# A change to a kernel

A Trainium2 kernel in raw Bass. Each change is traced through the code before it is run; then its result is given, and at the end why.

## The inputs

The reference program's inputs, by name, type and shape:

~~~text
L0_attn_hidden_states: float32 [1, 1024, 512]
L0_attn_wq: float32 [512, 512]
L0_attn_bq: float32 [512]
L0_attn_wk: float32 [512, 512]
L0_attn_bk: float32 [512]
L0_attn_wv: float32 [512, 512]
L0_attn_bv: float32 [512]
L0_attn_wl: float32 [512, 512]
L0_attn_bl: float32 [512]
L0_ffn_gate: float32 [8, 16]
L0_ffn_kernel: float32 [512, 512]
L0_ffn_bias: float32 [512]
L0_ffn_lora_A: float32 [16, 32, 512]
L0_ffn_lora_B: float32 [16, 512, 32]
L0_ffn_lora_A_shared: float32 [32, 512]
L0_ffn_lora_B_shared: float32 [512, 32]
L0_c: float32 [1, 512]
L0_wmod: float32 [512, 3072]
~~~

## The kernel

This version passes the check below. Parts that the changes do not touch are left out, as marked.

~~~python
from contextlib import ExitStack
from concourse import mybir
F32 = mybir.dt.float32
F32R = mybir.dt.float32r
ALU = mybir.AluOpType
ACT = mybir.ActivationFunctionType
AX_X = mybir.AxisListType.X
AX_XY = mybir.AxisListType.XY
P = 128
BANKS = 8
BANK = 512
EPS = 1e-5
# ... lines 13 to 16 left out
def bank_plan(NB, IC, NSH, NCT):
    def half(k, n):
        return range(k * n, (k + 1) * n)
    uses = [("mod_attn", 0, "v")]
    uses += [("h_t", i, "a") for i in half(0, IC)]
# ... lines 22 to 46 stand in the diff
        uses += [("ax", j, "v"), ("out", j, "v")]
        if j == 0:
            uses += [("ctx_t", i, "v") for i in half(1, NCT)]
    uses += [("out", NB, "v")]
    return uses
def adaln_block(nc, x, wq, bq, wk, bk, wv, bv, gate, kern, bias, lora_a, lora_b, lora_as, lora_bs, cond, wmod, out):
    tokens, hid = x.shape[1], x.shape[2]
    lora_n, rank = lora_a.shape[0], lora_a.shape[1]
    D = 16
    H = hid // D
    NB = tokens // P
    IC = hid // P
    HALF = 2
    SLOT = 4
    NBH = NB // HALF
    SIDE = 2
    STACK = 2
    QUAD = SIDE * STACK
    HT = tokens // HALF
    NG2 = HT // (SLOT * QUAD)
    GP = SIDE * NG2
    GB = BANK // (SLOT * H)
    NSH = NG2 // GB
    NCH = NSH // 2
    CH = 2 * BANK
    RCH = CH // H
    NCT = D // 4
    SCALE = float(D) ** -0.5
    W = IC * hid
    NH = IC * HT
    XN_ACT = range(NBH // 2, NBH)
    XN_DVE = NB - len(XN_ACT)
    QCOLS = SLOT * H * GP // 4
    assert NB == 8 and IC == 4 and H == 32 and gate.shape[0] == NB and lora_n * rank == hid and rank == 32
    NG = P // rank
    uses = bank_plan(NB, IC, NSH, NCT)
    parts = out_parts(NB, hid)
    use_no = {(s, i): u for u, (s, i, _) in enumerate(uses)}
    with ExitStack() as ctx:
        def sb(name, cols, dt=F32):
            return ctx.enter_context(nc.sbuf_tensor(name, [P, cols], dt))
        def sem(name):
            return ctx.enter_context(nc.semaphore(name))
# ... lines 90 to 92 left out
        def at(name, kb, cols, dt=F32):
            return nc.alloc_sbuf_tensor_at(name, [P, cols], dt, offset=area + kb * KB)[:]
# ... lines 95 to 97 left out
        wq_nat_r = at("wq_nat", 40, W)
        wv_nat_r = at("wv_nat", 48, W)
        h_full = at("h_full", 56, NH)
        diag = [at("diag0", 0, SLOT * H * GP), at("diag1", 32, SLOT * H * GP)]
        xn2_r = at("xn2", 0, NH)
# ... lines 103 to 131 stand in the diff
        gb_bc = sb("gb_bc", hid)
        bs_nat_r = sb("bs_nat", IC * rank)
        ident = sb("ident", P)
# ... lines 135 to 138 left out
        gate_col = sb("gate_col", IC * NB)
# ... lines 140 to 152 left out
        def chunked(reg):
            return reg.rearrange("p (c n) -> p c n", c=IC)
        xn = [t.rearrange("p (j n) -> p j n", j=NBH) for t in x_r]
        xr = [t.rearrange("p (j n) -> p j n", j=NBH) for t in xres_r]
# ... lines 157 to 167 left out
        v_q = [t.rearrange("p (q n) -> p q n", q=QUAD) for t in v_st]
        diag_s = [t.rearrange("p (s n) -> p s n", s=SLOT) for t in diag]
# ... lines 170 to 179 left out
        h2F = h2_full.rearrange("p (j c t) -> p j c t", j=NBH, c=IC)
        gmix = gmix_r[:].rearrange("p (c n) -> p c n", c=IC)
        la_nat, lb_nat = chunked(la_nat_r), chunked(lb_nat_r)
        as_nat = ga_bc
        b_tail = ga_bc
# ... lines 185 to 193 stand in the diff
        dve_chain = sem("dve_chain")
        pool_chain = sem("pool_chain")
        cond_in = sem("cond_in")
# ... lines 197 to 199 left out
        x_in = [sem(f"x_in{j}") for j in range(NB)]
# ... lines 201 to 204 left out
        gate_in = sem("gate_in")
        kern_in = sem("kern_in")
# ... lines 207 to 210 left out
        k_diag_in = [sem(f"k_diag_in{k}") for k in range(HALF)]
        v_diag_in = [sem(f"v_diag_in{k}") for k in range(HALF)]
        q_diag_in = [sem(f"q_diag_in{k}") for k in range(HALF)]
        b_tail_in = sem("b_tail_in")
        b_eff_in = [sem(f"b_eff_in{b}") for b in range(NB)]
        out_sent = sem("out_sent")
        ident_made = sem("ident_made")
        diag_zero = sem("diag_zero")
# ... lines 219 to 222 left out
        h_split = sem("h_split")
        silu_ready = sem("silu_ready")
        mod_summed = sem("mod_summed")
        kern_hi_made = sem("kern_hi_made")
        kern_split = sem("kern_split")
        h2_begun = sem("h2_begun")
        h2_hi_made = sem("h2_hi_made")
        h2_split = sem("h2_split")
        bias_scaled = sem("bias_scaled")
        biased = sem("biased")
# ... lines 233 to 238 stand in the diff
        exp_c = sem("exp_c")
        var_ready = sem("var_ready")
        std_ready = sem("std_ready")
        xn_ready = sem("xn_ready")
# ... lines 243 to 253 left out
        masks_made = sem("masks_made")
        kern_scaled = sem("kern_scaled")
        tail_scaled = sem("tail_scaled")
# ... lines 257 to 263 stand in the diff
        def written(stage, i):
            return use_no[stage, i] + 1
        def emptied(stage, i):
            u = use_no[stage, i]
            who = uses[u][2]
            return (dve_emptied if who == "v" else act_emptied), sum(1 for w in uses[:u + 1] if w[2] == who)
        block = ctx.enter_context(nc.Block())
        @block.sync
        def _(sp):
            sp.dma_start(silu[:, 0:IC], cond[0].rearrange("(c p) -> p c", p=P),
# ... lines 274 to 283 stand in the diff
                sp.dma_start(wm_attn[:, c, :], wm[:, c, 0:2 * hid]).then_inc(wm_attn_in[c], 16)
            for c in range(IC):
                sp.dma_start(wk_nat[:, c, :],
                             wk.rearrange("(h c d) n -> c d h n", c=IC, d=D)[c]).then_inc(wk_in, 16)
            for c in range(IC):
                sp.dma_start(wq_nat[:, c, :],
                             wq.rearrange("(h c d) n -> c d h n", c=IC, d=D)[c]).then_inc(wq_in, 16)
            for j in range(NBH, NB):
                load_x(j)
            for n, bias_row in enumerate((bk, bq)):
                for c in range(IC):
                    sp.dma_start(b_col[:, n * IC + c:n * IC + c + 1],
                                 bias_row.rearrange("(h c d) -> c d h", c=IC, d=D)[c],
                                 allow_slow_non_contiguous=True).then_inc(b_col_in, 16)
            sp.dma_start(b_col[:, 2 * IC:3 * IC], bv.rearrange("(p c) -> p c", c=IC),
                         allow_slow_non_contiguous=True).then_inc(b_col_in, 16)
            sp.dma_start(wv_nat, wv.rearrange("(p c) n -> p c n", c=IC)).then_inc(wv_in, 16)
# ... lines 301 to 306 stand in the diff
                        sp.dma_start(dst(s, a), rows[:, s, a, :]).then_inc(done, 16)
            def k_to_diagonal(k):
                sp.wait_ge(diag_zero, SLOT * (k + 1))
                sp.wait_ge(*emptied("k", (k + 1) * IC - 1))
                to_diagonal(k_sa[k], lambda s, a: diag_s[k][row(s, a):row(s, a) + D, s, :], k_diag_in[k])
            def q_to_diagonal(k):
                sp.wait_ge(q2_zero, STACK)
                sp.wait_ge(*emptied("q", (k + 1) * IC - 1))
                to_diagonal(q_sa[k], lambda s, a: q2_a[row(s, a):row(s, a) + D, a, :], q_diag_in[k])
            def v_to_diagonal(k):
                sp.wait_ge(psum_written, written("scores", (k + 1) * NSH - 1))
                sp.wait_ge(*emptied("v", (k + 1) * IC - 1))
# ... lines 319 to 368 stand in the diff
                sp.dma_start(orow[:, j, cols], xr[j // NBH][:, j % NBH, cols]).then_inc(out_sent, 16)
            sp.wait_ge(out_sent, 16 * len(parts))
        @block.gpsimd
        def _(pool):
# ... lines 373 to 379 left out
            def take_lo(k):
                for i in range(IC):
                    c = slice(i * BANK, (i + 1) * BANK)
# ... lines 383 to 398 stand in the diff
                                    gate_col[:].unsqueeze(2).to_broadcast([P, IC * NB, rank]),
                                    rank_mask[:].unsqueeze(1).to_broadcast([P, IC * NB, rank]),
                                    ALU.mult).then_inc(gmix_made, 1)
            def shift_rows(c):
                pool.wait_ge(max_ready, c + 1)
                rows = s_rows[c // NCH][:, c % NCH]
                nc.gpsimd.tensor_tensor(rows, rows,
                                        rmax[:, c % 2 * RCH:(c % 2 + 1) * RCH].unsqueeze(2).to_broadcast([P, RCH, H]),
                                        ALU.subtract).then_inc(shifted, 1)
            def normalise_rows(c):
                pool.wait_ge(inv_ready, c + 1)
                rows = s_rows[c // NCH][:, c % NCH]
                nc.gpsimd.tensor_tensor(rows, rows,
                                        rinv[:, c % 2 * RCH:(c % 2 + 1) * RCH].unsqueeze(2).to_broadcast([P, RCH, H]),
                                        ALU.mult).then_inc(normed, 1)
            def gate_ctx(s, n):
                pool.wait_ge(*emptied("ctx", s + n - 1))
                part = ctx_q[:, :, s % NSH * GB:(s % NSH + n) * GB, :]
                nc.gpsimd.tensor_tensor(part, part,
                                        ga_col[:].unsqueeze(1).unsqueeze(1).to_broadcast([P, QUAD, n * GB, D]),
                                        ALU.mult).then_inc(ctx_gated, 1)
# ... lines 420 to 426 left out
            nc.gpsimd.tensor_tensor(bias_bc[:], bias_bc[:], gb_bc[:], ALU.mult).then_inc(bias_scaled, 1)
            pool.wait_ge(kern_in, 16)
            nc.gpsimd.tensor_tensor(chunked(kern_nat), chunked(kern_nat),
# ... lines 430 to 464 stand in the diff
        @block.scalar
        def _(act):
            def empty(stage, i, dst, src=None):
                act.wait_ge(psum_written, written(stage, i))
                nc.scalar.activation(dst, bank(stage, i) if src is None else src, ACT.Copy).then_inc(act_emptied, 1)
            act.wait_ge(cond_in, 16)
            nc.scalar.activation(silu[:, IC:2 * IC], silu[:, 0:IC], ACT.Exp, scale=-1.0).then_inc(exp_c, 1)
            def take_hi(stage, i, hi):
                act.wait_ge(psum_written, written(stage, i))
                nc.scalar.activation(hi[:, i * BANK:(i + 1) * BANK], bank(stage, i), ACT.Copy).then_inc(w_hi_made, 1)
            def deviations(k, j0, j1):
                act.wait_ge(var_ready, k + 1)
                nc.scalar.activation(std[:, j0:j1], mv[:].rearrange("p (j s) -> p j s", s=2)[:, j0:j1, 1],
                                     ACT.Sqrt).then_inc(std_ready, 1)
            def h_t(i):
                act.wait_ge(psum_written, written("h_t", i))
                nc.scalar.activation(h_full[:, i % IC * BANK:(i % IC + 1) * BANK], bank("h_t", i), ACT.Identity,
                                     bias=modc[:, i % IC:i % IC + 1],
                                     scale=modc[:, IC + i % IC:IC + i % IC + 1]).then_inc(act_emptied, 1)
            def h_high_part(i):
                act.wait_ge(*emptied("h_t", i))
                c = slice(i % IC * BANK, (i % IC + 1) * BANK)
                nc.scalar.activation(hT_hi[i // IC][:, c], h_full[:, c], ACT.Copy).then_inc(h_hi_made, 1)
            def project(stage, i, dst, n):
                act.wait_ge(psum_written, written(stage, i))
                c = i % IC
                src = bank(stage, i)
                if stage == "q":
                    src = src.rearrange("p (n g) -> p n g", g=GP)
                nc.scalar.activation(dst[i // IC][:, c], src, ACT.Identity,
                                     bias=b_col[:, n * IC + c:n * IC + c + 1]).then_inc(act_emptied, 1)
            def project_v(i):
                act.wait_ge(psum_written, written("v", i))
                c = i % IC
                nc.scalar.activation(v_n[i // IC][:, c],
                                     bank("v", i).rearrange("p (s q g) -> p s q g", s=SLOT, q=QUAD), ACT.Identity,
                                     bias=b_col[:, 2 * IC + c:2 * IC + c + 1]).then_inc(act_emptied, 1)
# ... lines 502 to 506 left out
            act.wait_ge(*emptied("mod_attn", 0))
            h_t(0)
            h_high_part(0)
            for i in range(1, IC):
# ... lines 511 to 536 stand in the diff
                for s in (2 * c, 2 * c + 1):
                    n = s % NSH
                    empty("scores", s, sreg[c // NCH][:, n * BANK:(n + 1) * BANK])
# ... lines 540 to 544 left out
            for c in range(NCH):
                scores(c)
                if c:
                    exp_chunk(c - 1)
            project("q", IC, q_n, 1)
# ... lines 550 to 556 stand in the diff
                n = s % NSH
                nc.scalar.activation(ctx_w[:, :, n * GB * D:(n + 1) * GB * D],
                                     bank("ctx", s).rearrange("p (u q n) -> p u q n", u=2, q=QUAD)[:, 0],
                                     ACT.Copy, scale=half_mask[:, 0:1]).then_inc(ctx_low, 1)
            for c in range(NCH, 2 * NCH):
# ... lines 562 to 570 stand in the diff
                                 bank("as_t", 0)[:, 0:IC * rank].rearrange("p (c r) -> p c r", c=IC)
                                 .unsqueeze(2).to_broadcast([P, IC, NB, rank]), ACT.Copy).then_inc(act_emptied, 1)
            empty("bs_t", 0, b_tail[rank:2 * rank, :], bank("bs_t", 0)[0:rank, :])
            for i in range(IC):
                empty("b_t", i, b_t[:, i, :])
# ... lines 576 to 590 stand in the diff
                    act.wait_ge(psum_written, written("ax", j - NBH))
                    act.wait_ge(h2_split, j - NBH + 1)
                for c in range(IC):
                    ins = nc.scalar.activation(h2F[:, j % NBH, c, :], bank("h2_t", j)[:, c * P:(c + 1) * P],
                                               ACT.Identity, bias=modc[:, 2 * IC + c:2 * IC + c + 1],
                                               scale=modc[:, 3 * IC + c:3 * IC + c + 1])
                    if j == 0 and c < IC - 1:
                        ins.then_inc(h2_begun, 1)
                ins.then_inc(act_emptied, 1)
            def h2_high_part(j):
                act.wait_ge(*emptied("h2_t", j))
                if j >= NBH:
# ... lines 603 to 615 stand in the diff
                    h2_t(j + 1)
                if j >= 2:
                    act.wait_ge(psum_written, written("out", j - 2))
# ... lines 619 to 629 stand in the diff
        def _(dve):
            chain = [0]
            def link(ins):
                chain[0] += 1
                ins.then_inc(dve_chain, 1)
# ... lines 635 to 638 left out
            link(nc.vector.reciprocal(silu[:, 3 * IC:4 * IC], silu[:, 2 * IC:3 * IC]))
            nc.vector.tensor_tensor(silu[:, 2 * IC:3 * IC], silu[:, 0:IC], silu[:, 3 * IC:4 * IC],
                                    ALU.mult).then_inc(silu_ready, 1)
# ... lines 642 to 648 stand in the diff
                    ins = nc.vector.bn_aggr(mv_v[:, j, :], stats[:, 6 * j:6 * j + 6])
                link(ins)
                nc.vector.tensor_scalar(mv_v[:, j0:j1, 1], mv_v[:, j0:j1, 1], EPS, None, ALU.add).then_inc(var_ready, 1)
            def normalise(k, j0, j1, dst, x_v, by_act=range(0)):
                dve.wait_ge(std_ready, k + 1)
                link(nc.vector.reciprocal(rstd[:, j0:j1], std[:, j0:j1]))
                if by_act:
                    a = slice(by_act[0], by_act[-1] + 1)
                    nc.vector.scalar_tensor_tensor(out=shift[:], in0=mv_v[:, a, 0], scalar=-1.0, in1=rstd[:, a],
                                                   op0=ALU.mult, op1=ALU.mult).then_inc(shift_ready, 1)
                for j in range(j0, j1):
                    if j in by_act:
                        continue
                    nc.vector.tensor_scalar(dst(j), x_v[j // NBH][:, j % NBH, :], mv_v[:, j, 0:1], rstd[:, j:j + 1],
                                            ALU.subtract, ALU.mult).then_inc(xn_ready, 1)
# ... lines 664 to 745 left out
            def ctx_high_part(s):
                dve.wait_ge(ctx_low, s + 1)
                n = s % NSH
                dst = ctx_w[:, :, n * GB * D:(n + 1) * GB * D]
                nc.vector.scalar_tensor_tensor(
                    out=dst, in0=bank("ctx", s).rearrange("p (u q n) -> p u q n", u=2, q=QUAD)[:, 1],
                    scalar=half_mask[:, 1:2], in1=dst, op0=ALU.mult, op1=ALU.add).then_inc(dve_emptied, 1)
# ... lines 753 to 759 left out
            for c in range(NCH, 2 * NCH + 2):
                if c < 2 * NCH:
# ... lines 762 to 776 stand in the diff
                for i in range(NCT):
                    dve.wait_ge(psum_written, written("ctx_t", k * NCT + i))
                    dst = xr_ds[k][:, 4 * i:4 * i + 4]
                    nc.vector.tensor_tensor(dst, bank("ctx_t", k * NCT + i).rearrange("p (d s h) -> p d s h", d=4, h=H),
                                            dst, ALU.add).then_inc(dve_emptied, 1)
                dve.wait_ge(*emptied("ctx_t", (k + 1) * NCT - 1))
            def split_h2(j):
                c = slice(j % NBH * hid, (j % NBH + 1) * hid)
                dve.wait_ge(h2_hi_made, j + 1)
                nc.vector.tensor_tensor(h2_lo[:, c], h2_full[:, c], h2_hi[:, c].bitcast(F32),
                                        ALU.subtract).then_inc(h2_split, 1)
            def to_xn2(j):
# ... lines 789 to 804 stand in the diff
                nc.vector.tensor_tensor(ax_parts[2 * rank:4 * rank, c], bank("ax", j)[0:2 * rank, 0:P],
                                        ax_parts[0:2 * rank, c].bitcast(F32), ALU.subtract).then_inc(dve_emptied, 1)
# ... lines 807 to 810 left out
                if j in (1, 3):
                    dve.wait_ge(psum_written, written("h2_t", j))
                    normalise(4 + j // 2, j + 3, j + 5, to_xn2, xr)
                dve.wait_ge(biased, j + 1)
                for n, (_, cols) in enumerate(parts):
                    if parts[n][0] == j:
                        dve.wait_ge(psum_written, written("out", n))
# ... lines 818 to 824 left out
        def _(pe):
            def take(stage, i):
                u = use_no[stage, i]
                if u >= BANKS:
                    pe.wait_ge(*emptied(*uses[u - BANKS][0:2]))
                return bank(stage, i)
# ... lines 831 to 850 left out
            def project(stage, i, w_hi, w_lo):
                dst = take(stage, i)
                for c in range(IC):
                    ins = project_part(dst, i // IC, i % IC, c, w_hi, w_lo)
                ins.then_inc(psum_written, 1)
# ... lines 856 to 863 left out
            def h_t(k):
                for i in range(IC):
                    transposes("h_t", k * IC + i, [xn[k][:, j, i * P:(i + 1) * P] for j in range(NBH)])
# ... lines 867 to 871 left out
            pe.wait_ge(xn_ready, NBH - len(XN_ACT))
# ... lines 873 to 876 left out
            for c in range(IC):
# ... lines 878 to 880 left out
                pe.wait_ge(h_split, c + 1)
                pe.wait_ge(*emptied("wk_t", c))
                for o in range(IC):
# ... lines 884 to 889 stand in the diff
            pe.wait_ge(wv_in, 16)
# ... lines 891 to 901 stand in the diff
            pe.wait_ge(ones_made, 1)
            pe.wait_ge(wm_used, IC - 1)
            dst = take("mod_ffn", 0)
            for n in range(2 * IC):
                ins = nc.tensor.matmul(dst[:, n:n + 1], wm_sum[:, hid + n * P:hid + (n + 1) * P], ones[:, 0:1],
                                       start=True, stop=True)
            ins.then_inc(psum_written, 1)
# ... lines 909 to 912 left out
            def scores(k):
                pe.wait_ge(k_diag_in[k], 16 * SLOT * STACK)
                pe.wait_ge(q_diag_in[k], 16 * SLOT * STACK)
                for s in range(NSH):
                    dst = take("scores", k * NSH + s)
                    for n in range(GB):
                        for side in range(SIDE):
                            g = side * NG2 + s * GB + n
                            r = slice(side * STACK * H, (side + 1) * STACK * H)
                            ins = nc.tensor.matmul(dst[r, n * P:(n + 1) * P].rearrange("p (e c) -> p e c", c=IC),
                                                   q2_g[:, g], diag_k[k][:, g], start=True, stop=True)
                    ins.then_inc(psum_written, 1)
            def context(k):
                pe.wait_ge(v_diag_in[k], 16 * QUAD)
                for s in range(NSH):
                    if s % 2 == 0:
                        pe.wait_ge(turned, k * NCH + s // 2 + 1)
                    to = take("ctx", k * NSH + s).rearrange("p (u q g e c) -> p g u q e c", u=2, q=QUAD, g=GB, c=IC)
                    for n in range(GB):
                        g = s * GB + n
                        for y in range(2):
                            r = slice(y * 2 * H, (y + 1) * 2 * H)
                            ins = nc.tensor.matmul(to[r, n], pT_g[k][:, g, r], diag_v[k][:, g, 2 * y:2 * y + 2],
                                                   start=True, stop=True)
                    ins.then_inc(psum_written, 1)
# ... lines 938 to 946 stand in the diff
            transposes("bs_t", 0, [bs_nat[:, c, :] for c in range(IC)])
            pe.wait_ge(lb_in, 16 * IC)
            weight_t("b_t", lb_nat, range(IC))
            pe.wait_ge(la_in, 16)
            pe.wait_ge(gmix_made, 1)
            for i in range(IC):
                dst = take("a_eff", i)
                for c in range(IC):
                    ins = nc.tensor.matmul(dst[:, 0:NB * rank], la_nat[:, c, i * P:(i + 1) * P], gmix[:, c, :],
                                           start=(c == 0), stop=(c == IC - 1))
                ins.then_inc(psum_written, 1)
            def ctx_t(k):
                pe.wait_ge(ctx_gated, (k + 1) * NSH // 2)
# ... lines 960 to 965 stand in the diff
                transposes("h2_t", j, [xn2[:, j % NBH, c * P:(c + 1) * P] for c in range(IC)])
            def out_part(n, j, cols):
                dst = take("out", n)[:, 0:cols.stop - cols.start]
                for c in range(IC):
# ... lines 970 to 988 stand in the diff
                if 0 < j < NB - 1:
                    h2_t(j + 1)
                if j == 0:
                    pe.wait_ge(*emptied("a_eff", IC - 1))
                dst = take("ax", j)[0:2 * rank, 0:P]
                for c in range(IC):
                    if j == 0 and c < IC - 1:
                        pe.wait_ge(h2_begun, c + 1)
                    elif c == IC - 1 or c == 0:
                        pe.wait_ge(*emptied("h2_t", j))
                    ins = nc.tensor.matmul(dst, a_cat[:, c, j, :], h2F[:, j % NBH, c, :], start=(c == 0),
                                           stop=(c == IC - 1))
                ins.then_inc(psum_written, 1)
                if j == 0:
                    pe.wait_ge(kern_split, 1)
# ... lines 1004 to 1030 left out
~~~

## The check

Each version is built for the chip and then run in the instruction-level simulator with its race detector on. The run must end, and the outputs must be finite and agree with the reference within bounds. A version can fail by a data race, a semaphore race, a deadlock, NaN or inf, wrong values, a read of memory that it has not written, or a refusal by the build. The simulator fills memory that was never written with NaN and refuses most reads of bytes that still belong to an earlier tile.

## Change 1, to the kernel above

~~~diff
--- before.py
+++ after.py
@@ -22,25 +22,26 @@
     uses += [("wk_t", i, "v") for i in range(IC)]
     uses += [("k", i, "a") for i in half(0, IC)]
     uses += [("wq_t", i, "v") for i in range(IC)]
+    uses += [("h_t", i, "a") for i in half(1, IC)]
     uses += [("q", i, "a") for i in range(2)]
     uses += [("wv_t", i, "v") for i in range(IC)]
     uses += [("q", i, "a") for i in range(2, IC)]
-    uses += [("h_t", i, "a") for i in half(1, IC)]
-    uses += [("v", i, "a") for i in half(0, IC)]
     uses += [("k", i, "a") for i in range(IC, IC + 2)]
     uses += [("mod_ffn", 0, "v"), ("gate_attn", 0, "v"), ("gate_ffn", 0, "v")]
     uses += [("k", i, "a") for i in range(IC + 2, 2 * IC)]
     uses += [("scores", s, "a") for s in half(0, NSH)]
     uses += [("q", i, "a") for i in half(1, IC)]
+    uses += [("v", i, "a") for i in half(0, IC)]
+    uses += [("scores", s, "a") for s in half(1, NSH)]
     uses += [("v", i, "a") for i in half(1, IC)]
-    uses += [("scores", s, "a") for s in half(1, NSH)]
     uses += [("ctx", s, "v") for s in half(0, NSH)]
     uses += [("as_t", 0, "a"), ("bs_t", 0, "a")]
     uses += [("b_t", i, "a") for i in range(IC)]
     uses += [("a_eff", i, "a") for i in range(IC)]
     uses += [("ctx_t", i, "v") for i in half(0, NCT)]
+    uses += [("b_eff", 0, "a"), ("b_eff", 1, "a")]
     uses += [("ctx", s, "v") for s in half(1, NSH)]
-    uses += [("b_eff", 0, "a"), ("b_eff", 1, "a"), ("h2_t", 0, "a"), ("h2_t", 1, "a")]
+    uses += [("h2_t", 0, "a"), ("h2_t", 1, "a")]
     for j in range(NB):
         if 0 < j < NB - 1:
             uses += [("h2_t", j + 1, "a")]
@@ -103,29 +104,30 @@
         h2_full = at("h2_full", 8, NH)
         h2_hi = at("h2_hi", 16, NH, F32R)
         h2_lo = at("h2_lo", 24, NH, F32R)
-        b_hi_r = at("b_hi", 32, NB * hid, F32R)
-        b_lo_r = at("b_lo", 48, NB * hid, F32R)
+        b_lo_r = at("b_lo", 32, NB * hid, F32R)
         q2_r = at("q2", 64, STACK * H * GP)
         ctx_r = at("ctx_c", 64, NH)
         b_t_r = at("b_t", 72, W)
-        stage_k0, stage_v0, lb_nat_r = at("k0", 80, NH), at("v0", 80, NH), at("lb_nat", 80, W)
-        stage_q0, stage_k1, la_nat_r = at("q0", 88, NH), at("k1", 88, NH), at("la_nat", 88, W)
+        stage_k0, stage_k1, kern_nat = at("k0", 80, NH), at("k1", 80, NH), at("kern_nat", 80, W)
+        stage_q0, stage_v0, lb_nat_r = at("q0", 88, NH), at("v0", 88, NH), at("lb_nat", 88, W)
+        tail_hi, tail_lo = at("tail_hi", 88, hid, F32R), at("tail_lo", 90, hid, F32R)
+        b_raw_hi_r = at("b_raw_hi", 92, 2 * hid, F32R)
         wm_sum = at("wm_sum", 96, W)
         wm_next = at("wm_next", 104, W)
-        hT_hi = [at("hT_hi0", 112, NH, F32R), at("hT_hi1", 128, NH, F32R)]
-        hT_lo = [at("hT_lo0", 120, NH, F32R), at("hT_lo1", 136, NH, F32R)]
-        b_cat_r = at("b_cat", 96, NB * hid)
-        b_raw_r = at("b_raw", 116, 2 * hid)
-        kern_nat = at("kern_nat", 120, W)
-        kern_hi = at("kern_hi", 128, W, F32R)
-        kern_lo = at("kern_lo", 136, W, F32R)
-        wk_hi, wk_lo = at("wk_hi", 144, W, F32R), at("wk_lo", 152, W, F32R)
-        wq_hi, wq_lo = at("wq_hi", 160, W, F32R), at("wq_lo", 168, W, F32R)
+        wk_hi, wk_lo = at("wk_hi", 112, W, F32R), at("wk_lo", 120, W, F32R)
+        b_hi_r = at("b_hi", 96, NB * hid, F32R)
+        stage_q1, stage_v1 = at("q1", 120, NH), at("v1", 128, NH)
+        xres_r = [at("xres0", 120, NH), at("xres1", 128, NH)]
+        hT_hi = [at("hT_hi0", 128, NH, F32R), at("hT_hi1", 160, NH, F32R)]
+        hT_lo = [at("hT_lo0", 136, NH, F32R), at("hT_lo1", 168, NH, F32R)]
+        wq_hi, wq_lo = at("wq_hi", 144, W, F32R), at("wq_lo", 152, W, F32R)
         wv_hi, wv_lo = at("wv_hi", 176, W, F32R), at("wv_lo", 184, W, F32R)
-        stage_q1, stage_v1 = at("q1", 144, NH), at("v1", 152, NH)
-        xres_r = [at("xres0", 144, NH), at("xres1", 152, NH)]
+        b_raw_r, b_raw_lo_r = at("b_raw", 136, 2 * hid), at("b_raw_lo", 136, 2 * hid, F32R)
+        kern_hi = at("kern_hi", 160, W, F32R)
+        kern_lo = at("kern_lo", 168, W, F32R)
+        la_nat_r = at("la_nat", 176, W)
         a_cat_r = at("a_cat", 184, IC * NB * 2 * rank)
-        steps = [at("steps0", 96, (NCH + 1) * CH), at("steps1", 160, (NCH + 1) * CH)]
+        steps = [at("steps0", 96, (NCH + 1) * CH), at("steps1", 140, (NCH + 1) * CH)]
         gmix_r = sb("gmix", IC * NB // NG * P)
         b_col = sb("b_col", 3 * IC)
         ga_bc = sb("ga_bc", hid)
@@ -185,9 +187,8 @@
         bs_nat = bs_nat_r[:].rearrange("p (c r) -> p c r", c=IC)
         b_t = chunked(b_t_r)
         a_cat = a_cat_r.rearrange("p (c b r) -> p c b r", c=IC, b=NB)
-        b_cat, b_hi, b_lo = (t.rearrange("p (b o) -> p b o", b=NB)
-                             for t in (b_cat_r, b_hi_r, b_lo_r))
-        b_raw = b_raw_r.rearrange("p (q o) -> p q o", q=2)
+        b_hi, b_lo = (t.rearrange("p (b o) -> p b o", b=NB) for t in (b_hi_r, b_lo_r))
+        b_raw, b_raw_hi, b_raw_lo = (t.rearrange("p (q o) -> p q o", q=2) for t in (b_raw_r, b_raw_hi_r, b_raw_lo_r))
         psum_written = sem("psum_written")
         dve_emptied = sem("dve_emptied")
         act_emptied = sem("act_emptied")
@@ -233,6 +234,8 @@
         ax_hi_made = sem("ax_hi_made")
         b_hi_made = sem("b_hi_made")
         b_split = sem("b_split")
+        tail_hi_made = sem("tail_hi_made")
+        tail_split = sem("tail_split")
         ga_ready = sem("ga_ready")
         gates_ready = sem("gates_ready")
         x_again = [sem(f"x_again{k}") for k in range(HALF)]
@@ -257,7 +260,7 @@
         b_scaled = sem("b_scaled")
         ones_made = sem("ones_made")
         def row(s, a):
-            return (s * STACK + a) * D
+            return (s % 2 * SLOT + s // 2 * STACK + a) * D
         def bank(stage, i):
             b = use_no[stage, i] % BANKS
             return ps[:, b * BANK:(b + 1) * BANK]
@@ -274,10 +277,8 @@
                          allow_slow_non_contiguous=True).then_inc(cond_in, 16)
             wm = wmod.rearrange("(c p) n -> p c n", p=P)
             x_rows = x[0].rearrange("(j p) n -> p j n", p=P)
-            x_abg = x[0].rearrange("(j b a g) n -> j a b g n", b=SIDE, a=STACK, g=NG2)
             def load_x(j):
-                for a in range(STACK):
-                    sp.dma_start(xn[j // NBH][GP * a:GP * (a + 1), j % NBH, :], x_abg[j, a]).then_inc(x_in[j], 16)
+                sp.dma_start(xn[j // NBH][:, j % NBH, :], x_rows[:, j, :]).then_inc(x_in[j], 16)
             for j in range(NBH):
                 load_x(j)
             for c in range(IC):
@@ -301,6 +302,11 @@
             for c, dst in ((0, wm_sum), (1, wm_next)):
                 sp.dma_start(dst, wm[:, c, 2 * hid:6 * hid]).then_inc(wm_rest_in[c], 16)
             sp.dma_start(bs_nat, lora_bs.rearrange("(c p) r -> p c r", p=P)).then_inc(lsh_in, 16)
+            for n in range(NG):
+                for c in range(IC):
+                    sp.dma_start(gate_col[rank * n:rank * (n + 1), c * NB:(c + 1) * NB],
+                                 gate[:, NG * c + n].partition_broadcast(rank),
+                                 allow_slow_non_contiguous=True).then_inc(gate_in, 16)
             def to_diagonal(rows, dst, done):
                 for s in range(SLOT):
                     for a in range(STACK):
@@ -319,50 +325,53 @@
                 for b in range(SIDE):
                     for a in range(STACK):
                         q = b * STACK + a
-                        sp.dma_start(diag_s[k][H * q:H * (q + 1), q, :],
-                                     v_q[k][:, a * SIDE + b, :]).then_inc(v_diag_in[k], 16)
+                        t = a * SIDE + b
+                        sp.dma_start(diag_s[k][H * q:H * (q + 1), t, :], v_q[k][:, t, :]).then_inc(v_diag_in[k], 16)
             k_to_diagonal(0)
-            for n in range(NG):
-                for c in range(IC):
-                    sp.dma_start(gate_col[rank * n:rank * (n + 1), c * NB:(c + 1) * NB],
-                                 gate[:, NG * c + n].partition_broadcast(rank),
-                                 allow_slow_non_contiguous=True).then_inc(gate_in, 16)
             for c in (2, 3):
                 sp.wait_ge(wm_used, c - 1)
                 sp.dma_start(wm_next, wm[:, c, 2 * hid:6 * hid]).then_inc(wm_rest_in[c], 16)
-                if c == 2:
-                    q_to_diagonal(0)
+            q_to_diagonal(0)
             sp.dma_start(bias_bc[:], bias.partition_broadcast(P)).then_inc(bias_in, 16)
-            sp.wait_ge(psum_written, written("v", IC - 1))
-            sp.dma_start(chunked(kern_nat), kern.rearrange("(c p) n -> p c n", p=P)).then_inc(kern_in, 16)
+            k_to_diagonal(1)
             sp.wait_ge(ga_ready, 1)
             sp.dma_start(as_nat[0:rank, :], lora_as[:, :]).then_inc(lsh_in, 16)
-            k_to_diagonal(1)
+            sp.wait_ge(psum_written, written("scores", NSH - 1))
+            q_to_diagonal(1)
+            sp.wait_ge(k_diag_in[1], 16 * SLOT * STACK)
+            sp.dma_start(chunked(kern_nat), kern.rearrange("(c p) n -> p c n", p=P)).then_inc(kern_in, 16)
             v_to_diagonal(0)
-            q_to_diagonal(1)
+            sp.wait_ge(q_diag_in[1], 16 * SLOT * STACK)
+            sp.dma_start(xr[0], x_rows[:, 0:NBH, :]).then_inc(x_again[0], 16)
             sp.wait_ge(v_diag_in[0], 16 * QUAD)
             for c in range(IC):
                 sp.dma_start(lb_nat[:, c, :].rearrange("p (n r) -> p n r", r=rank),
                              lora_b[:, c * P:(c + 1) * P, :].rearrange("n p r -> p n r")).then_inc(lb_in, 16)
-            sp.wait_ge(k_diag_in[1], 16 * SLOT * STACK)
+            sp.wait_ge(psum_written, written("v", 2 * IC - 1))
             sp.dma_start(la_nat, lora_a.rearrange("(c n) r i -> (n r) c i", n=NG)).then_inc(la_in, 16)
-            sp.wait_ge(q_diag_in[1], 16 * SLOT * STACK)
-            sp.dma_start(xr[0], x_rows[:, 0:NBH, :]).then_inc(x_again[0], 16)
             v_to_diagonal(1)
             sp.wait_ge(v_diag_in[1], 16 * QUAD)
             sp.dma_start(xr[1], x_rows[:, NBH:NB, :]).then_inc(x_again[1], 16)
             sp.wait_ge(psum_written, written("ctx", NSH - 1))
-            sp.wait_ge(tail_scaled, 1)
+            sp.wait_ge(tail_split, 1)
             shared = slice(rank, 2 * rank)
+            def tail_rows(src):
+                return src[shared, :].bitcast(F32).unsqueeze(1).to_broadcast([rank, NB, hid])
             for r0 in (rank, 3 * rank):
-                sp.dma_start(b_cat[r0:r0 + rank],
-                             b_tail[shared, :].unsqueeze(1).to_broadcast([rank, NB, hid])).then_inc(b_tail_in, 16)
+                sp.dma_start(b_hi[r0:r0 + rank].bitcast(F32), tail_rows(tail_hi)).then_inc(b_tail_in, 16)
+            def own_rows(b):
+                return slice(rank * (b % NG), rank * (b % NG + 1)), b // NG
             for b in range(NB):
-                q, r = b // NG, slice(rank * (b % NG), rank * (b % NG + 1))
+                r, q = own_rows(b)
                 if b % NG == 0:
-                    sp.wait_ge(b_scaled, q + 1)
+                    sp.wait_ge(b_split, q + 1)
                 for r0 in (0, 2 * rank):
-                    sp.dma_start(b_cat[r0:r0 + rank, b, :], b_raw[r, q, :]).then_inc(b_eff_in[b], 16)
+                    sp.dma_start(b_hi[r0:r0 + rank, b, :].bitcast(F32), b_raw_hi[r, q, :].bitcast(F32)).then_inc(b_eff_in[b], 16)
+            sp.wait_ge(psum_written, written("ctx", 2 * NSH - 1))
+            sp.dma_start(b_lo[shared].bitcast(F32), tail_rows(tail_lo)).then_inc(b_tail_in, 16)
+            for b in range(NB):
+                r, q = own_rows(b)
+                sp.dma_start(b_lo[0:rank, b, :].bitcast(F32), b_raw_lo[r, q, :].bitcast(F32)).then_inc(b_eff_in[b], 16)
             orow = out[0].rearrange("(j p) n -> p j n", p=P)
             for n, (j, cols) in enumerate(parts):
                 sp.wait_ge(*emptied("out", n))
@@ -383,16 +392,19 @@
                     pool.wait_ge(h_hi_made, k * IC + i + 1)
                     nc.gpsimd.tensor_tensor(hT_lo[k][:, c], h_full[:, c], hT_hi[k][:, c].bitcast(F32),
                                             ALU.subtract).then_inc(h_split, 1)
-            def clear(k):
-                for s in range(SLOT):
+            def clear(k, quarters):
+                for s in quarters:
                     nc.gpsimd.memset(diag_s[k][:, s, :], 0.0).then_inc(diag_zero, 1)
             take_lo(0)
             pool.wait_ge(psum_written, written("wk_t", IC - 1))
-            clear(0)
+            clear(0, range(SLOT))
             take_lo(1)
             pool.wait_ge(psum_written, written("h_t", 2 * IC - 1))
+            clear(1, [0, 1])
             pool.wait_ge(h_split, 2 * IC)
-            clear(1)
+            clear(1, [3])
+            pool.wait_ge(psum_written, written("wv_t", IC - 1))
+            clear(1, [2])
             pool.wait_ge(gate_in, 16 * NG * IC)
             pool.wait_ge(masks_made, 1)
             nc.gpsimd.tensor_tensor(gmix.rearrange("p c (b r) -> p (c b) r", r=rank),
@@ -430,35 +442,30 @@
                                     gb_bc[:].unsqueeze(1).to_broadcast([P, IC, hid]),
                                     ALU.mult).then_inc(kern_scaled, 1)
             shift_rows(NCH)
-            shift_rows(NCH + 1)
-            normalise_rows(NCH)
-            shift_rows(NCH + 2)
-            normalise_rows(NCH + 1)
-            shift_rows(NCH + 3)
-            normalise_rows(NCH + 2)
-            gate_ctx(0, 2)
-            normalise_rows(NCH + 3)
-            gate_ctx(2, 2)
-            gate_ctx(4, 2)
-            gate_ctx(6, 2)
+            for c in range(NCH + 1, 2 * NCH):
+                shift_rows(c)
+                normalise_rows(c - 1)
+            normalise_rows(2 * NCH - 1)
+            for s in range(0, NSH, 2):
+                gate_ctx(s, 2)
             pool.wait_ge(*emptied("bs_t", 0))
             pool.wait_ge(ctx_gated, NSH // 2)
             r = slice(rank, 2 * rank)
             nc.gpsimd.tensor_tensor(b_tail[r, :], b_tail[r, :], gb_bc[r, :], ALU.mult).then_inc(tail_scaled, 1)
-            pool.wait_ge(tail_scaled, 1)
-            for s, n in ((NSH, 2), (NSH + 2, 2), (NSH + 4, 2)):
-                gate_ctx(s, n)
-            def scale_b(i):
+            pool.wait_ge(tail_hi_made, 1)
+            nc.gpsimd.tensor_tensor(tail_lo[r, :], b_tail[r, :], tail_hi[r, :].bitcast(F32),
+                                    ALU.subtract).then_inc(tail_split, 1)
+            pool.wait_ge(tail_split, 1)
+            for i in range(2):
                 pool.wait_ge(*emptied("b_eff", i))
                 nc.gpsimd.tensor_tensor(b_raw[:, i, :], b_raw[:, i, :], gb_bc[:], ALU.mult).then_inc(b_scaled, 1)
-            gate_ctx(NSH + 6, 2)
-            scale_b(0)
+            for i in range(2):
+                pool.wait_ge(b_hi_made, i + 1)
+                nc.gpsimd.tensor_tensor(b_raw_lo[:, i, :], b_raw[:, i, :], b_raw_hi[:, i, :].bitcast(F32),
+                                        ALU.subtract).then_inc(b_split, 1)
+            for s in range(NSH, 2 * NSH, 2):
+                gate_ctx(s, 2)
             for j in range(NB):
-                if j == 1:
-                    scale_b(1)
-                pool.wait_ge(b_hi_made, j + 1)
-                nc.gpsimd.tensor_tensor(b_lo[0:2 * rank, j, :], b_cat[0:2 * rank, j, :],
-                                        b_hi[0:2 * rank, j, :].bitcast(F32), ALU.subtract).then_inc(b_split, 1)
                 pool.wait_ge(xn_ready, XN_DVE + j + 1)
                 x_j = xr[j // NBH][:, j % NBH, :]
                 nc.gpsimd.tensor_tensor(x_j, x_j, bias_bc[:], ALU.add).then_inc(biased, 1)
@@ -511,26 +518,23 @@
                 h_t(i)
             for i in range(1, IC):
                 h_high_part(i)
-            deviations(1, NBH, NB)
             for i in range(IC):
                 take_hi("wq_t", i, wq_hi)
+            deviations(1, NBH, NB)
             act.wait_ge(b_col_in, 16 * (2 * IC + 1))
             for i in range(IC):
                 project("k", i, k_n, 0)
+            act.wait_ge(h_split, IC)
+            for i in range(IC, 2 * IC):
+                h_t(i)
+                h_high_part(i)
             for i in range(2):
                 project("q", i, q_n, 1)
             for i in range(IC):
                 take_hi("wv_t", i, wv_hi)
             for i in range(2, IC):
                 project("q", i, q_n, 1)
-            act.wait_ge(h_split, IC)
-            for i in range(IC, 2 * IC):
-                h_t(i)
-                h_high_part(i)
             act.wait_ge(k_diag_in[0], 16 * SLOT * STACK)
-            for i in range(IC):
-                project_v(i)
-            act.wait_ge(q_diag_in[0], 16 * SLOT * STACK)
             for i in range(IC, 2 * IC):
                 project("k", i, k_n, 0)
             def scores(c):
@@ -550,7 +554,8 @@
             exp_chunk(NCH - 1)
             for i in range(IC + 1, 2 * IC):
                 project("q", i, q_n, 1)
-            for i in range(IC, 2 * IC):
+            act.wait_ge(q_diag_in[0], 16 * SLOT * STACK)
+            for i in range(IC):
                 project_v(i)
             def ctx_low_part(s):
                 act.wait_ge(psum_written, written("ctx", s))
@@ -562,9 +567,14 @@
                 scores(c)
                 if c > NCH:
                     exp_chunk(c - 1)
-            ctx_low_part(0)
+            project_v(IC)
+            project_v(IC + 1)
             exp_chunk(2 * NCH - 1)
-            for s in range(1, NSH):
+            project_v(IC + 2)
+            project_v(IC + 3)
+            act.wait_ge(kern_scaled, 1)
+            nc.scalar.activation(kern_hi, kern_nat, ACT.Copy).then_inc(kern_hi_made, 1)
+            for s in range(NSH):
                 ctx_low_part(s)
             act.wait_ge(psum_written, written("as_t", 0))
             nc.scalar.activation(a_cat[:, :, :, rank:2 * rank],
@@ -576,15 +586,20 @@
             for i in range(IC):
                 empty("a_eff", i, a_cat[:, i, :, 0:rank],
                       bank("a_eff", i)[:, 0:NB * rank].rearrange("p (b r) -> p b r", b=NB))
-            act.wait_ge(kern_scaled, 1)
-            nc.scalar.activation(kern_hi, kern_nat, ACT.Copy).then_inc(kern_hi_made, 1)
+            act.wait_ge(psum_written, written("b_t", IC - 1))
+            act.wait_ge(tail_scaled, 1)
+            r = slice(rank, 2 * rank)
+            nc.scalar.activation(tail_hi[r, :], b_tail[r, :], ACT.Copy).then_inc(tail_hi_made, 1)
+            for i in range(2):
+                empty("b_eff", i, b_raw[:, i, :])
+            for i in range(2):
+                act.wait_ge(b_scaled, i + 1)
+                nc.scalar.activation(b_raw_hi[:, i, :], b_raw[:, i, :], ACT.Copy).then_inc(b_hi_made, 1)
             deviations(2, 0, 2)
+            deviations(3, 2, 4)
             act.wait_ge(psum_written, written("ctx_t", NCT - 1))
             for s in range(NSH, 2 * NSH):
                 ctx_low_part(s)
-            def b_high_part(j):
-                act.wait_ge(b_eff_in[j], 16 * 2)
-                nc.scalar.activation(b_hi[:, j, :], b_cat[:, j, :], ACT.Copy).then_inc(b_hi_made, 1)
             def h2_t(j):
                 act.wait_ge(psum_written, written("h2_t", j))
                 if j >= NBH:
@@ -603,13 +618,9 @@
                     act.wait_ge(psum_written, written("out", j - NBH))
                 c = slice(j % NBH * hid, (j % NBH + 1) * hid)
                 nc.scalar.activation(h2_hi[:, c], h2_full[:, c], ACT.Copy).then_inc(h2_hi_made, 1)
-            for i in range(2):
-                empty("b_eff", i, b_raw[:, i, :])
             act.wait_ge(*emptied("mod_ffn", 0))
             h2_t(0)
             h2_high_part(0)
-            act.wait_ge(b_tail_in, 16 * 2)
-            deviations(3, 2, 4)
             h2_t(1)
             for j in range(NB):
                 if 0 < j < NB - 1:
@@ -619,11 +630,8 @@
                 act.wait_ge(psum_written, written("ax", j))
                 nc.scalar.activation(ax_parts[0:2 * rank, j % 2 * P:(j % 2 + 1) * P],
                                      bank("ax", j)[0:2 * rank, 0:P], ACT.Copy).then_inc(ax_hi_made, 1)
-                if j == 0:
-                    b_high_part(0)
                 if j + 1 < NB:
                     h2_high_part(j + 1)
-                    b_high_part(j + 1)
                 if j % 2 == 0 and j + 4 < NB:
                     deviations(4 + j // 2, j + 4, j + 6)
         @block.vector
@@ -642,7 +650,7 @@
             def layer_norm_stats(j0, j1, x_v, arrived=None):
                 for j in range(j0, j1):
                     if arrived:
-                        dve.wait_ge(arrived[j], 16 * STACK)
+                        dve.wait_ge(arrived[j], 16)
                     ins = nc.vector.bn_stats(stats[:, 6 * j:6 * j + 6], x_v[j // NBH][:, j % NBH, :])
                 link(ins)
                 for j in range(j0, j1):
@@ -762,15 +770,11 @@
                     row_max(c)
                 if NCH < c <= 2 * NCH:
                     row_sum(c - 1)
-                if c == 2 * NCH:
-                    ctx_high_part(0)
-                    ctx_high_part(1)
-                if c == 2 * NCH + 1:
-                    ctx_high_part(2)
-                    ctx_high_part(3)
                 if c > NCH + 1:
                     turn(c - 2)
-            for s in range(4, NSH):
+            dve.wait_ge(kern_hi_made, 1)
+            nc.vector.tensor_tensor(kern_lo, kern_nat, kern_hi.bitcast(F32), ALU.subtract).then_inc(kern_split, 1)
+            for s in range(NSH):
                 ctx_high_part(s)
             def add_x(k):
                 dve.wait_ge(x_again[k], 16)
@@ -789,16 +793,12 @@
                 return xn2[:, j % NBH, :]
             add_x(0)
             layer_norm_stats(0, 2, xr)
-            ctx_high_part(NSH)
-            ctx_high_part(NSH + 1)
+            layer_norm_stats(2, 4, xr)
             normalise(2, 0, 2, to_xn2, xr)
-            for s in range(NSH + 2, 2 * NSH):
+            normalise(3, 2, 4, to_xn2, xr)
+            for s in range(NSH, 2 * NSH):
                 ctx_high_part(s)
-            dve.wait_ge(kern_hi_made, 1)
-            nc.vector.tensor_tensor(kern_lo, kern_nat, kern_hi.bitcast(F32), ALU.subtract).then_inc(kern_split, 1)
-            layer_norm_stats(2, 4, xr)
             split_h2(0)
-            normalise(3, 2, 4, to_xn2, xr)
             for j in range(NB):
                 dve.wait_ge(ax_hi_made, j + 1)
                 c = slice(j % 2 * P, (j % 2 + 1) * P)
@@ -884,6 +884,8 @@
                     ins = project_part(take("k", o) if c == 0 else bank("k", o), 0, o, c, wk_hi, wk_lo)
                     if c == IC - 1:
                         ins.then_inc(psum_written, 1)
+            pe.wait_ge(xn_ready, XN_DVE)
+            h_t(1)
             pe.wait_ge(*emptied("wq_t", IC - 1))
             for i in range(2):
                 project("q", i, wq_hi, wq_lo)
@@ -891,11 +893,6 @@
             weight_t("wv_t", wv_nat, range(IC))
             for i in range(2, IC):
                 project("q", i, wq_hi, wq_lo)
-            pe.wait_ge(xn_ready, XN_DVE)
-            h_t(1)
-            pe.wait_ge(*emptied("wv_t", IC - 1))
-            for i in range(IC):
-                project("v", i, wv_hi, wv_lo)
             pe.wait_ge(h_split, 2 * IC)
             for i in range(IC, IC + 2):
                 project("k", i, wk_hi, wk_lo)
@@ -938,9 +935,12 @@
             scores(0)
             for i in range(IC, 2 * IC):
                 project("q", i, wq_hi, wq_lo)
+            pe.wait_ge(*emptied("wv_t", IC - 1))
+            for i in range(IC):
+                project("v", i, wv_hi, wv_lo)
+            scores(1)
             for i in range(IC, 2 * IC):
                 project("v", i, wv_hi, wv_lo)
-            scores(1)
             context(0)
             pe.wait_ge(lsh_in, 32)
             transposes("as_t", 0, [as_nat[0:rank, c * P:(c + 1) * P] for c in range(IC)])
@@ -960,6 +960,13 @@
                 for i in range(NCT):
                     transposes("ctx_t", k * NCT + i, [ctx_c[:, d] for d in range(4 * i, 4 * i + 4)])
             ctx_t(0)
+            pe.wait_ge(*emptied("b_t", IC - 1))
+            for i in range(2):
+                dst = take("b_eff", i)
+                for c in range(IC):
+                    ins = nc.tensor.matmul(dst, gmix[:, c, i * P:(i + 1) * P], b_t[:, c, :],
+                                           start=(c == 0), stop=(c == IC - 1))
+                ins.then_inc(psum_written, 1)
             context(1)
             def h2_t(j):
                 pe.wait_ge(xn_ready, XN_DVE + j + 1)
@@ -970,19 +977,14 @@
                     t = slice(j % NBH * hid + c * P, j % NBH * hid + (c + 1) * P)
                     o = slice(c * hid + cols.start, c * hid + cols.stop)
                     split_product(dst, h2_hi[:, t], h2_lo[:, t], kern_hi[:, o], kern_lo[:, o], c == 0, False)
-                pe.wait_ge(b_split, j + 1)
+                if j == 0:
+                    pe.wait_ge(b_tail_in, 16 * 3)
+                pe.wait_ge(b_eff_in[j], 16 * 3)
                 pe.wait_ge(*emptied("ax", j))
                 t = slice(j % 2 * P, (j % 2 + 1) * P)
                 nc.tensor.matmul(dst, ax_parts[:, t], b_hi[:, j, cols], start=False, stop=False)
                 nc.tensor.matmul(dst, ax_parts[0:2 * rank, t], b_lo[0:2 * rank, j, cols],
                                  start=False, stop=True).then_inc(psum_written, 1)
-            pe.wait_ge(*emptied("b_t", IC - 1))
-            for i in range(2):
-                dst = take("b_eff", i)
-                for c in range(IC):
-                    ins = nc.tensor.matmul(dst, gmix[:, c, i * P:(i + 1) * P], b_t[:, c, :],
-                                           start=(c == 0), stop=(c == IC - 1))
-                ins.then_inc(psum_written, 1)
             h2_t(0)
             h2_t(1)
             for j in range(NB):
~~~

### Trace

1. Hunks in order.
- `bank_plan`: `h_t` half 1 goes ahead of `q` 0; `v` half 0 goes before `scores` half 1; `v` half 1 after them; `b_eff` before `ctx` half 1.
- Address table: stages, `hT_*`, `wk_*`, `wq_*`, `kern_*`, `la_nat`, `steps1`, `xres` move; `b_cat` goes; `tail_hi/lo`, `b_raw_hi/lo` are new.
- Views and semaphores `tail_hi_made`, `tail_split`.
- `row(s, a)` is permuted.
- SP: natural-order `load_x`; gate loads earlier; diagonal order; `v` slot `t`; `b_hi`/`b_lo` filled by DMA.
- Pool: `clear` by quarters; gating order; tail and `b_raw` splits.
- ACT: new order; `b_high_part` gone.
- DVE: `x_in` count 16; `kern_lo` earlier; context order; statistics together.
- PE: the new order and new waits on `b_tail_in`, `b_eff_in`.

2. Sizes: NH = W = 2048 columns = 8 KiB; `diag` 32 KiB; `q2` 16; `steps` 5120 columns = 20; `b_hi`, `b_lo` 16; `b_raw*` 4; tails 2 each. NSH = 8, NCH = 4, NCT = 4, GP = 64. The highest end stays at 192.

3. Bank plan against queues. ACT order is h_t 0-3, k 0-3, h_t 4-7, q 0-1, q 2-3, k 4-7, scores 0-7, q 4-7, v 0-3, scores 8-15, v 4-7, as_t, bs_t, b_t, a_eff, b_eff, h2_t. That is exactly the order of the "a" uses, so `emptied` counts agree. PE's printed order matches also, `context(1)` following `b_eff`. DVE's printed "v" order is ctx 0-7, ctx_t 0-3, ctx 8-15.

4. Does natural token order break attention? A column inside block s is position (a, b, g). Formerly token order was (b, a, g), with `v` slot q = 2b+a, which was natural. Now position is the token and the slot is t = 2a+b, again natural. Scores contract q and k rows at the same `row(s, a)`, so that permutation cancels. The context contraction keeps v on partitions 32q, the block of side b and stack a.

5. Does old k data remain where the v diagonal must be zero? K writes slot s at `row(s, a)`: s=0 rows 0 and 16, s=1 rows 64 and 80, s=2 rows 32 and 48, s=3 rows 96 and 112. V writes slot t in block q: t=0 at 0, t=1 (a=0, b=1) at 64, t=2 at 32, t=3 at 96. Each v block covers exactly the k block of its slot. The new `row` closes this.

6. Addresses 0-64. `clear(1, [0, 1])` zeros 32-48, including `wq_nat` at 40, after `written("h_t", 7)`, later than wq_t in PE's queue. Quarter 3 is `h_full` at 56, cleared after `h_split` 8; each low part follows its high part, so all readers are done. Quarter 2 is `wv_nat` at 48, cleared after wv_t 3. The count is 4+2+1+1 = 8, matching `SLOT * (k + 1)`. What sits at 32-40 is in a left-out line; the wait is the one clear(1) had before. `b_lo` 32-48 is filled after `written("ctx", 15)`, the last read of diag1.

7. Addresses 80-96. `k1` over `k0`: ACT waits `k_diag_in[0]` 128. `kern_nat`: SP waits `k_diag_in[1]` 128. `v0` over `q0`: ACT waits `q_diag_in[0]`. `lb_nat`: `v_diag_in[0]` 64. `tail_hi` over `lb_nat`: ACT waits `written("b_t", IC - 1)`; `tail_lo` follows by `tail_hi_made`, and `b_raw_hi` is later on ACT. Each hand-over is by full DMA count or PE completion.

8. Addresses 96-160. `steps0` 96-116 covers `wm_*` and part of `wk_hi`; for `wm_sum` and `wk_hi`, scores 0 follows the mod matmuls and k 7 on PE, and matmuls complete in program order (TensorE page of the Trainium skill); for `wm_next`, last used on DVE, ACT waits `gates_ready` before scores 0. `q1` 120 over `wk_lo`: q 4 follows k 7. `v1` 128 over `hT_hi0`: v 4 follows v 3. `steps1` 140-160 covers the end of `hT_lo0` and all `wq_*`: scores 8 follows q 7 and v 3. `b_raw` 136-140 stops where `steps1` starts. `xres0` waits `q_diag_in[1]`, `xres1` waits `v_diag_in[1]`. `b_hi` 96-112 is filled after `written("ctx", 7)`, when context(0) has read `pT`.

9. Addresses 160-192. `kern_hi` over `hT_hi1` follows `project_v(7)` on ACT, hence v 7 on PE; `kern_lo` waits `kern_hi_made`. `la_nat` over `wv_hi` waits `written("v", 7)`. `a_cat` over `wv_lo` is written after as_t.

10. q2: `q_to_diagonal(1)` must not overwrite operands of scores(0). The order against `v_to_diagonal(0)` is reversed, but SP gains `wait_ge(psum_written, written("scores", NSH - 1))`. Closed.

11. `b_hi` rows: tails go to 32-63 and 96-127, own rows to 0-31 and 64-95. `b_lo` gets own rows 0-31 and tail 32-63. `b_tail_in` totals 2+1 = 3 DMAs; each `b_eff_in[b]` 2+1 = 3. PE waits 48 on each, the whole count, so no partial sum can meet them. Do reads of `b_raw_hi` race its write? SP waits `b_split` q+1; Pool's subtraction itself waited `b_hi_made`. For b=7 q=1, and the later `b_lo` loop already has `b_split` 2. Every row of both operands is written. The DMAs bitcast both sides to F32, so nothing casts, which the DMA page would restrict to GpSimd. Whether the build objects to a float32r operand filled by such a DMA, the Trainium skill does not say; the bytes are already rounded.

12. Early deadlock search. PE's h_t(1) now precedes q 0 and wv_t and needs `xn_ready` 6. ACT issues deviations(1) after taking wq_t 3. PE's order in the plan has wq_t before h_t(1), so that part does not circle. The DVE placement of normalise(1) relative to its wv_t split lies in lines left out; only if it followed wv_t would this stall. No printed line shows that.

13. Middle. SP issues both `wm_next` loads before waiting for q 3; PE's k 6 needs `wm_used` 3, so SP is not waiting on k 7 yet. k_to_diagonal(1) then needs k 7, independent of scores. q 7 on ACT needs exp of chunk 3, from Pool before its `kern_in` wait, so the kern load is reachable. ACT's `kern_scaled` is issued by Pool before shift_rows(4). No cycle.

14. End part. ACT's `tail_scaled` needs Pool's four gates, which need ctx 0-7 emptied, earlier on both engines. PE reaches b_eff after ctx_t(0), needing `ctx_gated` 4. ACT's deviations(2) and (3) need `var_ready` 3 and 4, which DVE gives before normalise(2); that waits `std_ready` 3. ACT's intervening `b_scaled` comes from Pool before its second-half gates. ctx_low(8) waits ctx_t 3 before rewriting the context. Pool adds bias to x_j only at `xn_ready` 6+j+1, after j's statistics and normalisation. Closed.

15. `x_in`: one DMA per tile, DVE waits 16. ACT's x reads follow `shift_ready`, derived from the same statistics, though its lines are partly left out.

16. Forecast: no fault is shown. The riskiest new access is the v diagonal over k data in permuted slots, closed by `row`; next is `b_hi` over `steps0`, closed by `written("ctx", NSH - 1)`. The residual doubt is the unseen DVE place of normalise(1) and the float32r operand fed by DMA. The version is expected to pass.

Verdict before the run: it passes the check (chance of passing: 77 in 100).

### Result

The version passed the check. It also gave the right result on a Trainium2 chip.

## Why change 1 passed

A near version failed with a data race:

~~~text
RaceCondition: Single-core race (core 0)
WRITE(diag1_57) without proper synchronization with prior op READ(wv_nat_54) which is PE instruction #169, but this WRITE is only synchronized with PE instructions through #144.
Prior Instruction I-1298 :  PE Matmult wait:S[dve_emptied]>=8 out=[dt.float32@ps_set+3584:[[4096, 128], [1, 128]]] in=[dt.float32@ident_set:[[128, 128], [1, 128]], dt.float32@wv_nat_54_set:[[2048, 128], [1, 128]]] start_tensor_calc=True stop_tensor_calc=True is_transpose=True tile_size=(128, 128) tile_position=(0, 0) 
Current Instruction I-312 :  PL Memset out=[dt.float32@diag1_57_set+4096:[[8192, 128], [1, 2048]]] mode=Const constant=0  update:S[diag_zero]++1
~~~

From that version to this one:

~~~diff
--- before.py
+++ after.py
@@ -393,14 +393,17 @@
                     nc.gpsimd.tensor_tensor(hT_lo[k][:, c], h_full[:, c], hT_hi[k][:, c].bitcast(F32),
                                             ALU.subtract).then_inc(h_split, 1)
-            def clear(k):
-                for s in range(SLOT):
+            def clear(k, quarters):
+                for s in quarters:
                     nc.gpsimd.memset(diag_s[k][:, s, :], 0.0).then_inc(diag_zero, 1)
             take_lo(0)
             pool.wait_ge(psum_written, written("wk_t", IC - 1))
-            clear(0)
+            clear(0, range(SLOT))
             take_lo(1)
             pool.wait_ge(psum_written, written("h_t", 2 * IC - 1))
+            clear(1, [0, 1])
             pool.wait_ge(h_split, 2 * IC)
-            clear(1)
+            clear(1, [3])
+            pool.wait_ge(psum_written, written("wv_t", IC - 1))
+            clear(1, [2])
             pool.wait_ge(gate_in, 16 * NG * IC)
             pool.wait_ge(masks_made, 1)
~~~

`diag1` starts at 32 KiB with four 8 KiB quarters, so quarter 2 covers 48 to 56, where `wv_nat` lies. Change 1 puts PE's `h_t(1)` ahead of `weight_t("wv_t", wv_nat, range(IC))`. In the passing kernel before it, `h_t(1)` came after those transposes, so `written("h_t", 2 * IC - 1)` also proved `wv_nat` read. The Trainium skill's TensorE page says matmuls complete in program order.

After the move that wait no longer covers them. The near version still ran the whole of `clear(1)` behind it and `h_split`. Its message names the pair: the memset at `diag1_57_set+4096`, quarter 2 (2 × 2048 elements), against the Matmult I-1298 reading `wv_nat_54`. That is PE #169, while the write was ordered only through #144. The Matmult's bank offset 3584 and its wait `dve_emptied` >= 8 fit `wv_t` 0, use 23, bank 7.

This version adds `pool.wait_ge(psum_written, written("wv_t", IC - 1))` before `clear(1, [2])`. The deciding rule, from the message, is that the write must be synchronized with the prior read. The near version on a chip: not run; zeroed value weights are likely if the memset wins.

The trace in hindsight. The forecast was right. Step 6 decided it: "Quarter 2 is `wv_nat` at 48, cleared after wv_t 3". The same step is false on 32 to 40: "the wait is the one clear(1) had before". The old `clear(1)` had two waits, `written("h_t", 7)` and `h_split` 8; quarters 0 and 1 now follow only the first. Step 16 ranked the v diagonal and `b_hi` as riskiest, and left out the reuse that failed in the near version. Step 12 rested on the unseen DVE place of `normalise(1)`, and step 13 on unseen Pool lines for chunk 3. The pass settles both, and the doubt in step 11 about a float32r operand filled by DMA; the chip result was right too.

To carry over. When a change reorders PE work, recheck each wait on a `psum_written` count that guards a buffer reuse: list every reader in the cleared range and confirm that its matmuls still precede the awaited one on PE.
